# A change to a kernel

A Trainium2 kernel in raw Bass. Each change is traced through the code before it is run; then its result is given, and at the end why.

## The inputs

From the reference program:

~~~python
kernel_name = 'mk_conv_attn_hybrid_d4_conv_nchw512_r4_a5e32b'
~~~

The reference program's inputs, by name, type and shape:

~~~text
x: float32 [4, 128, 16, 16]
L0_conv_norm_gamma: float32 [128]
L0_conv_norm_beta: float32 [128]
L0_conv_wq: float32 [128, 128]
L0_conv_bq: float32 [128]
L0_conv_wk: float32 [128, 128]
L0_conv_bk: float32 [128]
L0_conv_wv: float32 [128, 128]
L0_conv_bv: float32 [128]
L0_conv_wp: float32 [128, 128]
L0_conv_bp: float32 [128]
L1_conv_squeeze_w: float32 [16, 128]
L1_conv_squeeze_b: float32 [16]
L1_conv_expand1x1_w: float32 [64, 16]
L1_conv_expand1x1_b: float32 [64]
L1_conv_expand3x3_w: float32 [64, 16, 3, 3]
L1_conv_expand3x3_b: float32 [64]
L2_attn_Wq: float32 [128, 128]
L2_attn_Wk: float32 [128, 128]
L2_attn_Wv: float32 [128, 128]
L2_attn_Wo: float32 [128, 128]
L2_ffn_weight: float32 [128, 128]
L2_ffn_bias: float32 [128]
L3_attn_W_K: float32 [8, 16, 128]
L3_attn_W_Q: float32 [8, 16, 128]
L3_attn_W_V: float32 [8, 16, 128]
L3_attn_W_O: float32 [128, 128]
L3_ffn_W_router: float32 [128, 8]
L3_ffn_W1: float32 [8, 128, 512]
L3_ffn_b1: float32 [8, 512]
L3_ffn_W2: float32 [8, 512, 128]
L3_ffn_b2: float32 [8, 128]
~~~

## The kernel

This version passes the check below. Parts that the changes do not touch are left out, as marked.

~~~python
from contextlib import ExitStack
import concourse.bass as bass
from concourse import mybir
ALU = mybir.AluOpType
ACT = mybir.ActivationFunctionType
AX = mybir.AxisListType
F32 = mybir.dt.float32
BF16 = mybir.dt.bfloat16
F32R = mybir.dt.float32r
U32 = mybir.dt.uint32
C = 128
B, HH, WW = 4, 16, 16
LANES = 2
T = HH * WW
TT = T // 128
NT = B * TT
# ... lines 17 to 22 left out
E, HID = 8, 512
HC = HID // 128
UNITS = 6
TOK = B * T
BLOCKS = 2 * E
RING = 4
PIECES = 4
NEG = -1e30
ROUND = 1.5 * 2.0 ** 23
WIDTHS = dict(
# ... lines 33 to 39 stand in the diff
for _name, _width in WIDTHS.items():
    AT[_name] = _at
    _at += _width
PACKED = _at
FIRST = AT["wq"]
EARLY = AT["aq"]
GAMMA, BETA, BQ, BK, BV, BP, BSQ, BCONV = range(8)
def build(nc, x, packed, w1, w2, routes, out):
    with ExitStack() as ctx:
        attention_memory = ExitStack()
        def sb(name, shape, dt=F32, scope=ctx):
            return scope.enter_context(nc.sbuf_tensor(name, shape, dt))
        def each(name, shape, dt=F32, n=B, scope=ctx):
            return [sb(f"{name}{i}", shape, dt, scope) for i in range(n)]
        def sem(name):
            return ctx.enter_context(nc.semaphore(name))
        def sems(name, n=B):
            return [sem(f"{name}{i}") for i in range(n)]
        bank = [ctx.enter_context(nc.psum_tensor(f"bank{i}", [128, 512], F32)) for i in range(8)]
        two = [bank[4 * (n % 2) + 2 * (n // 2):][:2] for n in range(B)]
        lane = [bank[4 * (n % 2):][:4] for n in range(B)]
        h_bank = [lane[0][0], lane[0][1], lane[1][0], lane[1][1]]
        y_bank = [lane[0][3], lane[1][3]]
        r_bank = [h_bank[HC - 1], lane[0][2]]
        pk = sb("pk", [128, PACKED])
        def const(name, lo=0, hi=None):
            return pk[:, AT[name] + lo:AT[name] + (WIDTHS[name] if hi is None else hi)]
        def vec(i):
            return pk[:, AT["vecs"] + i:AT["vecs"] + i + 1]
        ident = const("ident")
        ident_bf = const("ident_bf").bitcast(BF16)
        neghalf = sb("neghalf", [128, B])
        idle_work = sb("idle_work", [128, 512], BF16)
        bq_scaled = sb("bq_scaled", [128, 1])
        w_fold = sb("w_fold", [128, 128])
        b_fold = sb("b_fold", [128, 1])
        w_sum = sb("w_sum", [128, 2])
# ... lines 77 to 82 stand in the diff
        gsq = sb("gsq", [128, B])
        gve = sb("gve", [128, B])
        grstd = sb("grstd", [128, B])
        ga = sb("ga", [128, B])
        gb = sb("gb", [128, B])
        stats = each("stats", [128, TT, 9])
        mv = each("mv", [128, TT, 2])
        rstd = each("rstd", [128, TT])
# ... lines 91 to 93 left out
        t = each("t", [128, TT, 128])
        ht = each("ht", [128, TT, 128])
        hT = each("hT", [128, T])
        fy = each("fy", [128, TT, 128], n=2)
        fz = each("fz", [128, TT, 128], n=2)
        vh = each("vh", [128, TT, 2 * (HG * HP + HD)])
        lg = sb("lg", [128, NT, E])
        top = sb("top", [128, NT, 8])
        topi = sb("topi", [128, NT, 8], U32)
        topf = sb("topf", [128, NT, 2])
        gap = sb("gap", [128, NT])
        den = sb("den", [128, NT])
        gate = sb("gate", [128, NT, 2])
        oneh = sb("oneh", [128, NT, E])
# ... lines 108 to 132 left out
        rb = each("rb", [128, TT, HEADS, HD], n=2, scope=attention_memory)
        rT = each("rT", [128, T], n=2, scope=attention_memory)
        attnT = each("attnT", [128, TT, 128], n=2, scope=attention_memory)
# ... lines 136 to 139 left out
        hb = each("hb", [128, HC, 512], n=2)
        hhi = each("hhi", [128, HC, 512], F32R, n=2)
        hlo = each("hlo", [128, HC, 512], F32R, n=2)
        sb("outputs_of_attention", [128, 3 * 1024])
        yc = each("yc", [128, 512], n=2)
        comb_b = each("comb_b", [128, 512], n=RING)
        combT = sb("combT", [E, TOK])
        group_in = sem("group_in")
        consts_in, consts2_in, out_stored = (sem(n) for n in ("consts_in", "consts2_in", "out_stored"))
        x_in = sems("x_in")
        idle_work_ready = sem("idle_work_ready")
        w_in = sems("w_in", 2)
# ... lines 152 to 157 stand in the diff
            fold_full, fold_ready, x1_ready = (sem(n) for n in (
                "qk_full", "v_full", "qk_ready", "v_ready", "s0_full", "max0_ready", "exp0_done", "p0_ready",
# ... lines 160 to 167 stand in the diff
        kM_ready, kM2_ready, av_ready = (sems(n, LANES) for n in ("kM_ready", "kM2_ready", "av_ready"))
        mixed, rb_ready, rT_full, rT_ready, attn_ready, wo_full, t_ready = (
            sems(n, LANES) for n in ("mixed", "rb_ready", "rT_full", "rT_ready", "attn_ready", "wo_full", "t_ready"))
        unseen_zeroed = sems("unseen_zeroed")
        s_full, max_ready, exp_done, pT_full, pT_ready = (
            sems(n) for n in ("s_full", "max_ready", "exp_done", "pT_full", "pT_ready"))
        ffn_full, ffn_copied, quantized, ffn_step, x3_ready = (
            sems(n, LANES) for n in ("ffn_full", "ffn_copied", "quantized", "ffn_step", "x3_ready"))
        lg_full, lg_ready = (sems(n, LANES) for n in ("lg_full", "lg_ready"))
        xlo_ready = sem("xlo_ready")
        gap_ready, exp_gap, comb_ready, combT_full, combT_ready, routes_stored = (
            sem(n) for n in ("gap_ready", "exp_gap", "comb_ready", "combT_full", "combT_ready", "routes_stored"))
        comb_in = sems("comb_in", RING)
        w_upper, w_ready = sem("w_upper"), sem("w_ready")
        h_full, h_ready, hlo_ready = sem("h_full"), sem("h_ready"), sem("hlo_ready")
        hhi_ready = [sem("hhi_even_ready"), sem("hhi_odd_ready")]
        y_full, yc_ready, acc_ready = sem("y_full"), sem("yc_ready"), sem("acc_ready")
        A_WQ, A_WK, A_WV, A_WO = ([const(f"{layer}{n}") for layer in "ac"] for n in "qkvo")
        A_MASK = [[const(f"{kind}{i}").bitcast(BF16) for i in range(TT)] for kind in ("band", "causal")]
        PAIRS = ((0, 1), (2, 3))
        LANE_NORMS = ((0, 0), (0, 1), (1, 0), (2, 0), (1, 1), (2, 1), (3, 0), (3, 1))
        LAST_NORM, LAST_ROUTES = 2, 6
# ... lines 190 to 195 stand in the diff
            return (a, n - LANES) if n >= LANES else (a - 1, n + LANES)
        def later(a, n):
            return (a, n + LANES) if n < LANES else (a + 1, n - LANES)
        def norm_bank(j, n):
            return (two[n][0], lane[n][2], lane[n][0], lane[n][2])[j]
        def logits_at(n):
            return lane[n][2][:, 0:TT * E]
# ... lines 203 to 227 left out
        def tiles(ap):
            return ap.rearrange("q (i c) -> q i c", i=TT)
        block = ctx.enter_context(nc.Block())
        @block.sync
        def _(sp):
            for n in range(B - 1):
                sp.dma_start(xs[n][:, :], x[n]).then_inc(x_in[n], 16)
            sp.dma_start(pk[:, FIRST:EARLY], packed[:, FIRST:EARLY]).then_inc(consts_in, 16)
            sp.dma_start(pk[:, EARLY:PACKED], packed[:, EARLY:PACKED]).then_inc(consts2_in, 16)
# ... lines 237 to 251 left out
            for h in range(2):
# ... lines 253 to 256 left out
                for blk in range(h * E, (h + 1) * E):
# ... lines 258 to 260 left out
                sp.wait_ge(acc_ready, h * E + E)
# ... lines 262 to 267 left out
        def _(pool):
            G = nc.gpsimd
            G.memset(neghalf[:, :], -0.5).then_inc(pool_pre, 1)
            for n in range(B):
                G.memset(stats[n][:, :, 6:8], 0.0)
                G.memset(stats[n][:, :, 8:9], 128 * 1e-5)
                G.memset(spad[n][:, :, :], 0.0).then_inc(pool_pre, 1)
                G.memset(vh[n][:, :, :], 0.0).then_inc(pool_pre, 1)
            pool.wait_ge(pool_pre, 1 + 2 * B)
# ... lines 277 to 284 stand in the diff
                y, z = fy[l], fz[l]
                G.tensor_tensor(z[:, :, :], z[:, :, :], y[:, :, :], ALU.subtract).then_inc(ffn_step[l], 1)
                pool.wait_ge(ffn_step[l], 2 * done + 1)
                G.tensor_tensor(z[:, :, :], z[:, :, :], y[:, :, :], ALU.add).then_inc(ffn_step[l], 1)
                pool.wait_ge(ffn_step[l], 2 * done + 2)
                G.tensor_tensor(t[n][:, :, :], t[n][:, :, :], z[:, :, :], ALU.add).then_inc(x3_ready[l], 1)
            def lower_tokens(n):
                cols = slice(n * T, (n + 1) * T)
                pool.wait_ge(lnT_ready[n % 2], normed(3, n))
                G.tensor_tensor(xlo[:, cols], hT[n][:, :], xhi[:, cols].bitcast(F32), ALU.subtract
                                ).then_inc(xlo_ready, 1)
            def masked_keys(a, n):
                pool.wait_ge(k_parts_ready[n % 2], passed(a, n) + 1)
                for h in range(HG, HEADS):
                    last = G.tensor_scalar(kM[n % 2][:, h, :], k_parts[n % 2][:, h // HG, :].bitcast(F32),
                                           const("headmask", h, h + 1), 1.0, ALU.mult, ALU.mult)
                last.then_inc(kM2_ready[n % 2], 1)
            for j in range(2):
                for p, ns in enumerate(PAIRS):
                    pool.wait_ge(ve_ready, 2 * j + p + 1)
                    of = slice(ns[0], ns[-1] + 1)
                    G.tensor_tensor(grstd[:, of], gve[:, of], neghalf[:, of], ALU.pow).then_inc(rstd_ready, 1)
            def zero_unseen(n):
                pool.wait_ge(pT0_full, n + 1)
                G.memset(prob[n][:, 0:2, :].rearrange("q b (h k) -> q (b h) k", k=T)[:, :, 0:BAND_FROM], 0.0
                         ).then_inc(unseen_zeroed[n], 1)
            def split_weights(e, i):
# ... lines 312 to 316 left out
                G.tensor_copy(w_hi[e][:, layer, cols], w_raw[e % 2][:, layer, cols]).then_inc(w_upper, 1)
                pool.wait_ge(w_upper, e * PIECES + i + 1)
                G.tensor_tensor(w_lo[e][:, layer, cols], w_raw[e % 2][:, layer, cols],
                                w_hi[e][:, layer, cols].bitcast(F32), ALU.subtract).then_inc(w_ready, 1)
                pool.wait_ge(w_ready, e * PIECES + i + 1)
            def binarized_weight():
                pool.wait_ge(w_mean_read, 1)
                fw = const("fw")
                G.tensor_scalar(w_less[:, :], fw, w_mean[:, 0:1], 1.0, ALU.is_lt, ALU.mult).then_inc(w_eff_step, 1)
                G.tensor_scalar(w_eff[:, :], fw, w_mean[:, 0:1], 1.0, ALU.is_gt, ALU.mult).then_inc(w_eff_step, 1)
                pool.wait_ge(w_eff_step, 2)
                G.tensor_tensor(w_eff[:, :], w_eff[:, :], w_less[:, :], ALU.subtract).then_inc(w_eff_step, 1)
                pool.wait_ge(w_eff_step, 3)
                G.tensor_tensor(w_eff[:, :], w_eff[:, :], fw, ALU.subtract).then_inc(w_eff_step, 1)
                pool.wait_ge(w_eff_step, 4)
                G.tensor_tensor(w_eff[:, :], w_eff[:, :], fw, ALU.add).then_inc(w_eff_step, 1)
                pool.wait_ge(w_eff_step, 5)
                G.tensor_scalar(w_eff[:, :], w_eff[:, :], w_mean[:, 1:2], 1.0, ALU.mult, ALU.mult
                                ).then_inc(w_eff_ready, 1)
            for n in range(B):
                zero_unseen(n)
            power(0, 0)
            power(0, 1)
            power(0, 2)
# ... lines 341 to 347 stand in the diff
            split_weights(0, 2)
            split_weights(0, 3)
            split_weights(1, 0)
# ... lines 351 to 353 left out
            split_weights(2, 0)
            split_weights(2, 1)
            masked_keys(0, 2)
# ... lines 357 to 388 stand in the diff
            masked_keys(1, 2)
            power(3, 1)
            power(3, 0)
            after_norm(3, 0)
            after_norm(3, 1)
# ... lines 394 to 415 left out
        def _(act):
            act.dma_start(pk[:, 0:FIRST], packed[:, 0:FIRST]).then_inc(group_in, 16)
            act.dma_start(xs[B - 1][:, :], x[B - 1]).then_inc(x_in[B - 1], 16)
            act.wait_ge(group_in, 16)
            nc.scalar.activation(bq_scaled[:, :], vec(BQ), ACT.Copy, scale=float(C) ** -0.5).then_inc(act_pre, 1)
            act.wait_ge(act_pre, 1)
            act.wait_ge(pool_pre, 1 + 2 * B)
            def copy(dst, src, scale=1.0):
                return nc.scalar.activation(dst, src, ACT.Copy, scale=scale)
            def turned(j, n):
                act.wait_ge(lnT_full[n % 2], normed(j, n))
                if j == 3:
                    copy(xhi[:, n * T:(n + 1) * T], norm_bank(j, n)[:, 0:T])
# ... lines 429 to 434 stand in the diff
                     ).then_inc(k_hi_ready[n % 2], 1)
            def upper_queries(a, n):
                act.wait_ge(aq_full[n % 2], passed(a, n) + 1)
                if passed(a, n):
                    b, m = earlier(a, n)
                    act.wait_ge(s_full[m], (b + 1) * UNITS)
                copy(q_hi[n % 2][:, :, :], lane[n][0][:, :].rearrange("r (g t) -> r g t", g=2), float(HD) ** -0.5
                     ).then_inc(q_hi_ready[n % 2], 1)
            def masked_keys(a, n, pair):
                act.wait_ge(k_parts_ready[n % 2], passed(a, n) + 1)
                for h in unit_heads(n, 2 * pair):
                    last = copy(kM[n % 2][:, h, :], k_parts[n % 2][:, 0, :].bitcast(F32),
                                const("headmask", h, h + 1))
# ... lines 448 to 461 left out
            def probs_turned(a, n, u):
                act.wait_ge(pT_full[n], a * UNITS + u + 1)
                if u >= 2:
                    act.wait_ge(mixed[n % 2], passed(a, n) * UNITS + u - 1)
                copy(probT[n][:, u % 2, :], lane[n][2][:, :]).then_inc(pT_ready[n], 1)
# ... lines 467 to 470 left out
            def turn_routes(h):
                act.wait_ge(combT_full, h + 1)
                copy(combT[:, h * 512:(h + 1) * 512], r_bank[h][0:E, :]).then_inc(combT_ready, 1)
            def hidden(blk, chunks=range(HC)):
# ... lines 475 to 477 left out
                for j in chunks:
                    act.wait_ge(h_full, blk * HC + j + 1)
# ... lines 480 to 485 left out
            def inverse_sums_turned(a, n):
                act.wait_ge(rT_full[n % 2], passed(a, n) + 1)
                copy(rT[n % 2][:, :], lane[n][2][:, 0:T]).then_inc(rT_ready[n % 2], 1)
            def first_queries(n):
                act.wait_ge(qk_full, n + 1)
                nc.scalar.activation(q[n][:, :], two[n][0][:, 0:T], ACT.Identity, bias=bq_scaled[:, :],
                                     scale=float(C) ** -0.5).then_inc(qk_ready, 1)
# ... lines 493 to 503 left out
            def first_probs_turned(n):
                act.wait_ge(pT0_full, n + 1)
                copy(probT[n][:, 0, :], two[n][1][:, :]).then_inc(pT0_ready, 1)
# ... lines 507 to 511 left out
            def squeezed(n):
                act.wait_ge(sq_full, n + 1)
                for g in range(2):
                    last = nc.scalar.activation(
                        spad[n][32 * g:32 * g + 32, 1:HH + 1, 2 - g:2 - g + WW],
                        two[n][1][32 * g:32 * g + 32, 0:T].rearrange("c (y x) -> c y x", y=HH), ACT.Relu,
                        bias=vec(BSQ)[32 * g:32 * g + 32, :])
                last.then_inc(spad_ready, 1)
            def convolved(n):
                act.wait_ge(conv_full, n + 1)
                nc.scalar.activation(conv_out[n][:, :], two[n][0][:, 0:T], ACT.Relu, bias=vec(BCONV)
# ... lines 523 to 534 left out
            first_exps(2)
            first_probs_turned(0)
            first_probs_turned(1)
# ... lines 538 to 543 stand in the diff
            convolved(1)
            squeezed(2)
            squeezed(3)
# ... lines 547 to 571 left out
            exps(0, 1, 4)
            probs_turned(0, 1, 3)
            exps(0, 0, 5)
# ... lines 575 to 580 stand in the diff
            inverse_sums_turned(0, 0)
            masked_keys(0, 3, 0)
            inverse_sums_turned(0, 1)
# ... lines 584 to 694 left out
        def _(pe):
            mm = nc.tensor.matmul
            def group_stats(j, p):
                pe.wait_ge(cs_ready, 2 * j + p + 1)
                ns = PAIRS[p]
# ... lines 700 to 706 stand in the diff
                if j == 2:
# ... lines 708 to 714 stand in the diff
                last.then_inc(lnT_full[n % 2], 1)
# ... lines 716 to 731 stand in the diff
                    pe.wait_ge(exp_done[m], (b + 1) * UNITS)
                for g in range(2):
                    last = mm(lane[n][1][:, g * T:(g + 1) * T], A_WK[a][:, g * 128:(g + 1) * 128], hT[n][:, :],
                              start=True, stop=True)
                last.then_inc(ak_full[n % 2], 1)
            def project_queries(a, n):
                pe.wait_ge(lnT_ready[n % 2], normed(2 * a, n))
                if passed(a, n):
                    b, m = earlier(a, n)
                    pe.wait_ge(exp_done[m], b * UNITS + UNITS - 1)
                for g in range(2):
                    last = mm(lane[n][0][:, g * T:(g + 1) * T], A_WQ[a][:, g * 128:(g + 1) * 128], hT[n][:, :],
                              start=True, stop=True)
                last.then_inc(aq_full[n % 2], 1)
            def values(a, n):
                pe.wait_ge(k_parts_ready[n % 2], passed(a, n) + 1)
                for i in range(TT):
                    last = mm(lane[n][1][:, i * 128:(i + 1) * 128], hT[n][:, i * 128:(i + 1) * 128], A_WV[a],
                              start=True, stop=True)
                last.then_inc(atv_full[n % 2], 1)
            def scores(a, n, u):
                if u == 0:
                    pe.wait_ge(q_lo_ready[n % 2], passed(a, n) + 1)
                if u in (0, 1):
                    pe.wait_ge(kM_ready[n % 2], 2 * passed(a, n) + u + 1)
                if u == SECOND_HALF:
                    pe.wait_ge(kM2_ready[n % 2], passed(a, n) + 1)
                if u == 1:
                    pe.wait_ge(av_ready[n % 2], passed(a, n) + 1)
# ... lines 761 to 765 left out
                dst = lane[n][u % 2][:, :].rearrange("q (h k) -> q h k", k=width)
                g = heads[0] // HG
                for part in (q_hi, q_lo):
                    mm(dst[:, :, keys], part[n % 2][:, g, i * 128:(i + 1) * 128],
                       kM[n % 2][:, heads[0]:heads[-1] + 1, keys],
                       start=(part is q_hi), stop=False, skip_group_check=True)
                seen = slice(128, T) if (a, i) == (1, 1) else keys
                dst = dst[:, :, seen]
                mask = A_MASK[a][i][:, seen].unsqueeze(1).to_broadcast(list(dst.shape))
                mm(dst, ident_bf, mask, start=False, stop=True, skip_group_check=True).then_inc(s_full[n], 1)
            def turn_probs(a, n, u):
# ... lines 777 to 780 left out
                elif p:
                    pe.wait_ge(t_ready[n % 2], p)
                if u == 1:
                    j = (0, 1, 1, 3)[p]
                    pe.wait_ge(lnT_ready[n % 2], normed(j, other(n)))
                    if j:
                        pe.wait_ge((ffn_copied if j == 1 else lg_ready)[n % 2], other(n) // 2 + 1)
# ... lines 788 to 791 left out
            def mix(a, ns, u):
                for n in ns:
# ... lines 794 to 799 left out
                    if u == 0 and not p:
                        pe.wait_ge(ln_ve[n % 2], normed(0, other(n)))
# ... lines 802 to 815 left out
            def turn_inverse_sums(a, n):
                pe.wait_ge(rb_ready[n % 2], passed(a, n) + 1)
# ... lines 818 to 822 left out
            def project_out(a, n):
                pe.wait_ge(attn_ready[n % 2], passed(a, n) + 1)
# ... lines 825 to 836 left out
            def hidden(blk, chunks=range(HC)):
# ... lines 838 to 843 left out
                for j in chunks:
                    if blk >= 1:
                        pe.wait_ge(h_ready, (blk - 1) * HC + j + 1)
                        if j % 2 == 0:
                            pe.wait_ge(hhi_ready[0], (blk - 1) * HC // 2 + j // 2 + 1)
# ... lines 849 to 855 left out
                    mm(h_bank[j][:, :], w_lo[e][:, 0, chunk], xhi[:, cols], start=False, stop=True).then_inc(h_full, 1)
            def down(blk, part=0, cols=slice(0, 512)):
# ... lines 858 to 860 left out
                for j in range(HC):
                    chunk = slice(j * 128, (j + 1) * 128)
                    pe.wait_ge(hhi_ready[j % 2], blk * HC // 2 + j // 2 + 1)
                    mm(sums, w_hi[e][:, 1, chunk], hhi[blk % 2][:, j, cols], start=(j == 0), stop=False)
                    mm(sums, w_lo[e][:, 1, chunk], hhi[blk % 2][:, j, cols], start=False, stop=False)
                    pe.wait_ge(hlo_ready, blk * HC + j + 1)
# ... lines 867 to 869 left out
            def keep_clock(free, times):
                for _ in range(times):
                    mm(free, idle_work[:, 0:128], idle_work[:, 0:free.shape[1]], start=True, stop=True)
            def first_project(n):
                pe.wait_ge(hn_ready, n + 1)
                mm(two[n][0][:, 0:T], const("wq"), hn[n][:, :], start=True, stop=True)
                mm(two[n][0][:, T:2 * T], const("wk"), hn[n][:, :], start=True, stop=True).then_inc(qk_full, 1)
# ... lines 877 to 888 left out
            def first_turn(n):
                pe.wait_ge(p0_ready, n + 1)
                pe.wait_ge(v_ready, n + 1)
                for kt in range(TT):
                    for i in range(TT):
                        last = nc.tensor.transpose(
                            two[n][1][:, kt * T + i * 128:kt * T + (i + 1) * 128],
                            prob[n][:, 0, i * T + kt * 128:i * T + (kt + 1) * 128], ident)
                last.then_inc(pT0_full, 1)
            def first_mix(n):
                pe.wait_ge(pT0_ready, n + 1)
                for kt in range(TT):
                    last = mm(two[n][0][:, 0:T], v0[n][:, kt * 128:(kt + 1) * 128],
                              probT[n][:, 0, kt * T:(kt + 1) * T], start=(kt == 0), stop=(kt == TT - 1))
                last.then_inc(av0_full, 1)
            def fold():
                mm(two[1][1][:, 0:128], const("wv"), const("wp"), start=True, stop=True)
                mm(two[1][1][:, 128:129], const("wp"), vec(BV), start=True, stop=True).then_inc(fold_full, 1)
            def turn_tokens(n):
                pe.wait_ge(x2_ready, n + 1)
                for i in range(TT):
                    last = nc.tensor.transpose(two[n][1][:, i * 128:(i + 1) * 128],
                                               x1[n][:, i * 128:(i + 1) * 128], ident)
# ... lines 912 to 921 stand in the diff
                last.then_inc(conv_full, 1)
            def weight_means():
                pe.wait_ge(w_sums_ready, 1)
                mm(two[0][1][:, 8:10], const("mean"), w_sum[:, :], start=True, stop=True).then_inc(w_means_ready, 1)
            rest_a = two[3][1][:, :]
            rest_b = two[0][0][:, :]
            pe.wait_ge(idle_work_ready, 1)
            keep_clock(rest_a, 8)
            pe.wait_ge(group_in, 16)
            group_stats(0, 0)
            keep_clock(rest_a, 5)
            group_stats(0, 1)
            keep_clock(rest_a, 1)
# ... lines 935 to 951 left out
            first_mix(1)
            first_turn(2)
            weight_means()
# ... lines 955 to 962 stand in the diff
            convolve(0)
            convolve(1)
            squeeze(2)
# ... lines 966 to 1004 left out
            scores(0, 1, 5)
            turn_probs(0, 1, 3)
            turn_probs(0, 0, 4)
# ... lines 1008 to 1013 stand in the diff
            turn_probs(0, 1, 5)
            turn_inverse_sums(0, 0)
# ... lines 1016 to 1175 left out
        def _(dve):
# ... lines 1177 to 1187 left out
            def first_stats(j, n, src):
                if j == 0:
                    dve.wait_ge(x_in[n], 16)
                else:
                    dve.wait_ge(x1_ready, n + 1)
                done[n] = mark(V.bn_stats(stats[n][:, 0, 0:6], src[n][:, :]))
            def group_moments(j, p):
# ... lines 1195 to 1201 left out
                V.tensor_tensor(cmv[:, of, 1], cmv[:, of, 1], csq[:, of], ALU.add).then_inc(cs_ready, 1)
# ... lines 1203 to 1210 left out
            def norm_variance(ns):
# ... lines 1212 to 1216 left out
                for n in ns:
# ... lines 1218 to 1220 left out
                    last.then_inc(ln_ve[n % 2], 1)
            def norm(j, n):
                dve.wait_ge(ln_rstd[n % 2], normed(j, n))
                for i in range(TT):
                    last = V.tensor_scalar(ht[n][:, i, :], t[n][:, i, :], mv[n][:, i, 0:1], rstd[n][:, i:i + 1],
                                           ALU.subtract, ALU.mult)
                last.then_inc(ln_h[n % 2], 1)
            def lower_keys(a, n):
                dve.wait_ge(k_hi_ready[n % 2], passed(a, n) + 1)
                low = k_parts[n % 2][64:128, :, :]
                V.tensor_tensor(low, lane[n][1][64:128, :].rearrange("r (g t) -> r g t", g=2), low.bitcast(F32),
                                ALU.subtract).then_inc(k_parts_ready[n % 2], 1)
            def lower_queries(a, n):
                dve.wait_ge(q_hi_ready[n % 2], passed(a, n) + 1)
                V.scalar_tensor_tensor(q_lo[n % 2][:, :, :], lane[n][0][:, :].rearrange("r (g t) -> r g t", g=2),
                                       float(HD) ** -0.5, q_hi[n % 2][:, :, :].bitcast(F32), ALU.mult, ALU.subtract
                                       ).then_inc(q_lo_ready[n % 2], 1)
            def masked_keys(a, n, pair):
                dve.wait_ge(k_parts_ready[n % 2], passed(a, n) + 1)
# ... lines 1240 to 1242 left out
                V.tensor_tensor(kM[n % 2][:, heads, :],
                                k_parts[n % 2][:, 0:1, :].bitcast(F32).to_broadcast(shape),
                                const("headmask")[:, heads].unsqueeze(2).to_broadcast(shape), ALU.mult
                                ).then_inc(kM_ready[n % 2], 1)
            def copy_values(a, n):
                dve.wait_ge(atv_full[n % 2], passed(a, n) + 1)
                halves = vh[n][:, :, :].rearrange("k t (g x) -> k (t g) x", g=2)[:, :, 0:HG * HP]
                V.tensor_copy(halves.rearrange("k s (r p) -> k s r p", p=HP)[:, :, :, 0:HD],
                              lane[n][1][:, 0:T].rearrange("k (s r d) -> k s r d", r=HG, d=HD)).then_inc(av_ready[n % 2], 1)
            def largest(a, n, u):
                dve.wait_ge(s_full[n], a * UNITS + u + 1)
                heads = unit_heads(n, u)
                V.tensor_reduce(negmax[n][:, unit_query(u), heads[0]:heads[-1] + 1],
                                lane[n][u % 2][:, :].rearrange("q (h k) -> q h k", h=len(heads))[:, :, unit_keys(a, u)],
# ... lines 1257 to 1269 left out
            def gates(h):
                of = slice(h * NT // 2, (h + 1) * NT // 2)
                shape = [128, NT // 2, E]
                def wide(ap):
                    return ap.unsqueeze(2).to_broadcast(shape)
                iota = const("iota").unsqueeze(1).to_broadcast(shape)
# ... lines 1276 to 1278 left out
                step(V.tensor_tensor(gate[:, of, 1], gap[:, of], gate[:, of, 0], ALU.mult))
                V.tensor_tensor(comb[:, of, :], iota, wide(topf[:, of, 0]), ALU.is_equal)
                step(V.tensor_tensor(oneh[:, of, :], iota, wide(topf[:, of, 1]), ALU.is_equal))
                V.tensor_tensor(comb[:, of, :], comb[:, of, :], wide(gate[:, of, 0]), ALU.mult)
                step(V.tensor_tensor(oneh[:, of, :], oneh[:, of, :], wide(gate[:, of, 1]), ALU.mult))
                V.tensor_tensor(comb[:, of, :], comb[:, of, :], oneh[:, of, :], ALU.add).then_inc(comb_ready, 1)
            def split_hidden(blk, chunks=range(HC)):
# ... lines 1286 to 1290 left out
                for j in chunks:
                    dve.wait_ge(h_ready, blk * HC + j + 1)
                    if j % 2 == 1:
                        V.tensor_copy(hhi[blk % 2][:, j, :], hb[blk % 2][:, j, :]).then_inc(hhi_ready[1], 1)
                    dve.wait_ge(hhi_ready[j % 2], blk * HC // 2 + j // 2 + 1)
                    V.tensor_tensor(hlo[blk % 2][:, j, :], hb[blk % 2][:, j, :], hhi[blk % 2][:, j, :].bitcast(F32),
                                    ALU.subtract).then_inc(hlo_ready, 1)
            def copy_probs(a, n, u):
                dve.wait_ge(pT_full[n], a * UNITS + u + 1)
                if u >= 2:
                    dve.wait_ge(mixed[n % 2], passed(a, n) * UNITS + u - 1)
# ... lines 1302 to 1309 stand in the diff
            def inverse_sums(a, n):
                dve.wait_ge(exp_done[n], (a + 1) * UNITS)
                step(V.reciprocal(rinv[n][:, :, :], sums[n][:, :, :]))
                V.tensor_copy(rb[n % 2][:, :, :, :], rinv[n][:, :, :].unsqueeze(3).to_broadcast([128, TT, HEADS, HD])
                              ).then_inc(rb_ready[n % 2], 1)
            def normalize(a, n):
                dve.wait_ge(rT_ready[n % 2], passed(a, n) + 1)
                dve.wait_ge(mixed[n % 2], (passed(a, n) + 1) * UNITS)
                V.tensor_tensor(attnT[n % 2][:, :, :], lane[n][3][:, 0:T].rearrange("d (n q) -> d n q", n=TT),
                                rT[n % 2][:, :].rearrange("d (n q) -> d n q", n=TT), ALU.mult).then_inc(attn_ready[n % 2], 1)
            def add_attention(a, n):
                l, p = n % 2, passed(a, n)
                dve.wait_ge(wo_full[l], p + 1)
                V.tensor_tensor(t[n][:, :, :], tiles(lane[n][2][:, 0:T]), t[n][:, :, :], ALU.add
                                ).then_inc(t_ready[l], 1)
                dve.wait_ge(t_ready[l], p + 1)
            def quantize(n):
                dve.wait_ge(ffn_copied[n % 2], n // 2 + 1)
                y, z = fy[n % 2], fz[n % 2]
                step(V.tensor_scalar(z[:, :, :], y[:, :, :], -1.0, 1.0, ALU.max, ALU.min))
                step(V.tensor_scalar(z[:, :, :], z[:, :, :], 7.0, ROUND, ALU.mult, ALU.add))
                V.tensor_scalar(z[:, :, :], z[:, :, :], ROUND, 1.0 / 7.0,
                                ALU.subtract, ALU.mult).then_inc(quantized[n % 2], 1)
            def logits(n):
                dve.wait_ge(lg_full[n % 2], n // 2 + 1)
                V.tensor_copy(lg[:, n * TT:(n + 1) * TT, :],
                              logits_at(n).rearrange("q (i e) -> q i e", i=TT)).then_inc(lg_ready[n % 2], 1)
# ... lines 1337 to 1344 left out
            def normed_input(n):
                dve.wait_ge(dve_step, done[n])
                V.tensor_scalar(hn[n][:, :], xs[n][:, :], ga[:, n:n + 1], gb[:, n:n + 1],
                                ALU.mult, ALU.subtract).then_inc(hn_ready, 1)
            def first_values(n):
                dve.wait_ge(v_full, n + 1)
                V.tensor_copy(v0[n][:, :], two[n][1][:, 0:T]).then_inc(v_ready, 1)
# ... lines 1352 to 1362 left out
            def first_residual(n):
                dve.wait_ge(av0_full, n + 1)
                V.scalar_tensor_tensor(x1[n][:, :], two[n][0][:, 0:T], b_fold[:, :], xs[n][:, :], ALU.add, ALU.add
                                       ).then_inc(x1_ready, 1)
            def normed_residual(n):
                dve.wait_ge(rstd_ready, 2 + n // 2 + 1)
                V.tensor_scalar(hn[n][:, :], x1[n][:, :], gmv[:, n, 0:1], grstd[:, n:n + 1],
                                ALU.subtract, ALU.mult).then_inc(hn_ready, 1)
# ... lines 1371 to 1375 left out
            def weight_means():
                dve.wait_ge(w_means_ready, 1)
                V.tensor_copy(w_mean[:, :], two[0][1][:, 8:10]).then_inc(w_mean_read, 1)
            def squeezed(n):
# ... lines 1380 to 1382 left out
                V.tensor_scalar(spad[n][64:96, 1:HH + 1, 0:WW],
                                two[n][1][64:96, 0:T].rearrange("c (y x) -> c y x", y=HH), vec(BSQ)[64:96, :], 0.0,
                                ALU.add, ALU.max).then_inc(spad2_ready, 1)
            def second_residual(n):
                dve.wait_ge(conv_ready, n + 1)
                V.tensor_tensor(x1[n][:, :], x1[n][:, :], conv_out[n][:, :], ALU.add).then_inc(x2_ready, 1)
# ... lines 1389 to 1450 left out
            norm(0, 0)
            second_residual(3)
            norm(0, 1)
# ... lines 1454 to 1464 left out
            largest(0, 1, 0)
            largest(0, 1, 1)
            largest(0, 0, 1)
# ... lines 1468 to 1475 stand in the diff
            largest(0, 0, 4)
            largest(0, 1, 4)
            copy_probs(0, 0, 2)
# ... lines 1479 to 1495 left out
            largest(0, 3, 0)
            add_attention(0, 1)
            copy_values(0, 3)
# ... lines 1499 to 1509 stand in the diff
            quantize(1)
            add_bias(0)
            largest(0, 2, 3)
            quantize(0)
            largest(0, 3, 4)
            largest(0, 3, 5)
            quantized_variance(1)
# ... lines 1517 to 1524 stand in the diff
            inverse_sums(0, 2)
            lower_keys(1, 1)
# ... lines 1527 to 1535 left out
            largest(1, 1, 0)
            add_attention(0, 3)
            add_attention(0, 2)
# ... lines 1539 to 1549 stand in the diff
            quantize(3)
            largest(1, 1, 4)
            add_bias(2)
            largest(1, 0, 3)
            quantize(2)
            quantized_variance(3)
            largest(1, 1, 5)
# ... lines 1557 to 1565 stand in the diff
            lower_keys(1, 3)
            lower_keys(1, 2)
            masked_keys(1, 2, 0)
# ... lines 1569 to 1582 left out
            norm(3, 1)
# ... lines 1584 to 1586 left out
            norm(3, 0)
# ... lines 1588 to 1609 left out
            def weigh(blk, cols=slice(0, 512), part=0):
                dve.wait_ge(y_full, blk + 1 + part)
                dve.wait_ge(comb_in[blk % RING], 16 * (blk // RING + 1))
                V.scalar_tensor_tensor(yc[blk % 2][:, cols], y_bank[(blk + part) % 2][:, cols],
                                       const("b2", blk % E, blk % E + 1), comb_b[blk % RING][:, cols],
                                       ALU.add, ALU.mult).then_inc(yc_ready, 1)
            def add_up(blk, cols=slice(0, 512), weighed=0):
                dve.wait_ge(yc_ready, weighed or blk + 1)
                h = blk // E
                if blk % E == 0:
                    for l in range(LANES):
                        dve.wait_ge(lnT_ready[l], normed(3, 2 * h + l))
                sums_at = acc[:, h * 512 + cols.start:h * 512 + cols.stop]
                V.tensor_tensor(sums_at, sums_at, yc[blk % 2][:, cols], ALU.add).then_inc(acc_ready, 1)
# ... lines 1624 to 1646 left out
def kernel(**inputs):
# ... lines 1648 to 1669 left out
    qi = np.arange(128)[:, None]
    ki = np.arange(256)[None, :]
    def bf16_pairs(v):
        bits = v.astype(f32).view(np.uint32)
        return ((bits + 0x7FFF + ((bits >> 16) & 1)) >> 16).astype(np.uint16).view(f32)
    def mask(valid):
        return bf16_pairs(np.where(valid, 0.0, NEG))
    band = [(ki <= qi + 128 * i) & (ki > qi + 128 * i - 64) for i in range(2)]
    causal = [ki <= qi + 128 * i for i in range(2)]
    ch = np.arange(128)
    parts = dict(
        group=(ch[:, None] // 4 == ch[None, :] // 4).astype(f32) * f32(0.25), vecs=vecs,
        wq=a["L0_conv_wq"].T, wk=a["L0_conv_wk"].T, wv=a["L0_conv_wv"],
        ident=np.eye(128, dtype=f32), wp=a["L0_conv_wp"].T,
        squeeze=squeeze, conv=conv.reshape(128, 384),
        aq=twice(a["L2_attn_Wq"].T), ak=twice(a["L2_attn_Wk"].T), av=a["L2_attn_Wv"].T,
        ao=paired_rows(a["L2_attn_Wo"].T),
        ident_bf=bf16_pairs(np.eye(128)), band0=mask(band[0][:, 0:128]), band1=mask(band[1]),
        fw=a["L2_ffn_weight"], fb=np.tile(a["L2_ffn_bias"][None, :], (128, 2)),
        mean=np.full((128, 128), 1.0 / C / C, f32),
        cq=twice(a["L3_attn_W_Q"].reshape(128, 128).T), ck=twice(a["L3_attn_W_K"].reshape(128, 128).T),
# ... lines 1691 to 1696 stand in the diff
    assert list(parts) == list(WIDTHS)
    packed = np.concatenate([np.ascontiguousarray(parts[n]) for n in parts], axis=1)
    arrays = {
        "x": np.ascontiguousarray(a["x"].reshape(B, C, T)), "packed": packed,
        "w1": np.ascontiguousarray(a["L3_ffn_W1"]), "w2": np.ascontiguousarray(a["L3_ffn_W2"]),
# ... lines 1702 to 1704 left out
    out = nc.dram_tensor("out", (B, C, T), F32, kind="ExternalOutput").ap()
    routes = nc.dram_tensor("routes", (E, TOK), F32, kind="Internal").ap()
    build(nc, *ins, routes, out)
    r = run_bass_kernel_spmd(nc, [arrays], core_ids=[0])
    return r.results[0]["out"].reshape(B, C, HH, WW)
~~~

## The check

Each version is built for the chip and then run in the instruction-level simulator with its race detector on. The run must end, and the outputs must be finite and agree with the reference within bounds. A version can fail by a data race, a semaphore race, a deadlock, NaN or inf, wrong values, a read of memory that it has not written, or a refusal by the build. The simulator fills memory that was never written with NaN and refuses most reads of bytes that still belong to an earlier tile.

## Change 1, to the kernel above

~~~diff
--- before.py
+++ after.py
@@ -33,7 +33,7 @@
     group=128, vecs=8, wq=128, wk=128, wv=128, ident=128, wp=128, squeeze=96, conv=3 * 128,
     aq=256, ak=256, av=128, ao=128, ident_bf=64, band0=64, band1=128, fw=128, fb=256, mean=128,
     cq=256, ck=256, cv=128, co=128, causal0=64, causal1=128, headmask=8, router=8,
-    iota=8, b1=E * HC, b2=E,
+    centre=128, iota=8, b1=E * HC, b2=E,
 )
 AT = {}
 _at = 0
@@ -77,6 +77,7 @@
         w_mean = sb("w_mean", [128, 2])
         w_less = sb("w_less", [128, 128])
         w_eff = sb("w_eff", [128, 128])
+        w_eff_centred = sb("w_eff_centred", [128, 128])
         cmv = sb("cmv", [128, B, 2])
         csq = sb("csq", [128, B])
         gmv = sb("gmv", [128, B, 2])
@@ -152,6 +153,8 @@
         dve_step, pool_pre, act_pre = sem("dve_step"), sem("pool_pre"), sem("act_pre")
         w_sums_ready, w_means_ready, w_eff_ready = sem("w_sums_ready"), sem("w_means_ready"), sem("w_eff_ready")
         w_mean_read, w_eff_step = sem("w_mean_read"), sem("w_eff_step")
+        centre_full, centred, w_eff_full, w_eff_centred_ready = (
+            sem(n) for n in ("centre_full", "centred", "w_eff_full", "w_eff_centred_ready"))
         cs_ready, gs_ready, ve_ready, rstd_ready, hn_ready = (
             sem(n) for n in ("cs_ready", "gs_ready", "ve_ready", "rstd_ready", "hn_ready"))
         qk_full, v_full, qk_ready, v_ready, s0_full, max0_ready, exp0_done, p0_ready, pT0_full, pT0_ready, av0_full, \
@@ -160,8 +163,8 @@
                 "pT0_full", "pT0_ready", "av0_full", "fold_full", "fold_ready", "x1_ready"))
         sq_full, spad_ready, spad2_ready, conv_full, conv_ready, x2_ready, tok_full = (
             sem(n) for n in ("sq_full", "spad_ready", "spad2_ready", "conv_full", "conv_ready", "x2_ready", "tok_full"))
-        ln_ve, ln_rstd, ln_h, lnT_full, lnT_ready = (
-            sems(n, LANES) for n in ("ln_ve", "ln_rstd", "ln_h", "lnT_full", "lnT_ready"))
+        ln_ve, ln_rstd, ln_h, ln_diag, lnT_full, lnT_ready = (
+            sems(n, LANES) for n in ("ln_ve", "ln_rstd", "ln_h", "ln_diag", "lnT_full", "lnT_ready"))
         ak_full, aq_full, k_hi_ready, q_hi_ready, k_parts_ready, q_lo_ready, atv_full = (
             sems(n, LANES) for n in (
                 "ak_full", "aq_full", "k_hi_ready", "q_hi_ready", "k_parts_ready", "q_lo_ready", "atv_full"))
@@ -190,6 +193,12 @@
         LAST_PARTS = (slice(0, 384), slice(384, 512))
         def normed(j, n):
             return LANE_NORMS.index((j, n // LANES)) + 1
+        NORMED_HERE = ((0, 0), (3, 0), (3, 1))
+        SCALED_IN_TURN = ((0, 1), (2, 0), (2, 1))
+        def written(j, n):
+            return NORMED_HERE.index((j, n // LANES)) + 1
+        def scaled(j, n):
+            return SCALED_IN_TURN.index((j, n // LANES)) + 1
         def passed(a, n):
             return a * (B // LANES) + n // LANES
         def earlier(a, n):
@@ -277,8 +286,13 @@
             def power(j, n):
                 pool.wait_ge(ln_ve[n % 2], normed(j, n))
                 G.tensor_tensor(rstd[n][:, :], mv[n][:, :, 1], neghalf[:, 0:TT], ALU.pow).then_inc(ln_rstd[n % 2], 1)
+            def scales(j, n):
+                pool.wait_ge(ln_rstd[n % 2], normed(j, n))
+                for i in range(TT):
+                    last = G.tensor_scalar(ht[n][:, i, :], ident, rstd[n][:, i:i + 1], 1.0, ALU.mult, ALU.mult)
+                last.then_inc(ln_diag[n % 2], 1)
             def after_norm(j, n):
-                pool.wait_ge(ln_h[n % 2], normed(j, n))
+                pool.wait_ge(ln_h[n % 2], written(j, n))
             def add_quantized(n):
                 l, done = n % 2, n // 2
                 pool.wait_ge(quantized[l], done + 1)
@@ -341,7 +355,8 @@
             power(0, 3)
             masked_keys(0, 0)
             masked_keys(0, 1)
-            after_norm(0, 3)
+            scales(0, 2)
+            scales(0, 3)
             binarized_weight()
             split_weights(0, 0)
             split_weights(0, 1)
@@ -357,32 +372,28 @@
             masked_keys(0, 3)
             power(1, 1)
             power(1, 0)
-            after_norm(1, 0)
-            after_norm(1, 1)
             split_weights(2, 2)
             split_weights(2, 3)
             add_quantized(1)
             add_quantized(0)
             power(2, 1)
+            scales(2, 1)
             power(2, 0)
-            after_norm(2, 0)
-            after_norm(2, 1)
+            scales(2, 0)
             split_weights(3, 0)
             split_weights(3, 1)
             masked_keys(1, 1)
             masked_keys(1, 0)
             power(1, 3)
             power(1, 2)
-            after_norm(1, 2)
-            after_norm(1, 3)
             split_weights(3, 2)
             split_weights(3, 3)
             add_quantized(3)
             add_quantized(2)
             power(2, 3)
+            scales(2, 3)
             power(2, 2)
-            after_norm(2, 2)
-            after_norm(2, 3)
+            scales(2, 2)
             split_weights(4, 0)
             split_weights(4, 1)
             masked_keys(1, 3)
@@ -429,6 +440,17 @@
                 if j == 3:
                     copy(acc[:, n * T:(n + 1) * T], norm_bank(j, n)[:, T:2 * T])
                 copy(hT[n][:, :], norm_bank(j, n)[:, 0:T]).then_inc(lnT_ready[n % 2], 1)
+            def centred_weights():
+                act.wait_ge(centre_full, 1)
+                copy(pk[:, AT["aq"]:AT["av"]], two[0][0][:, :]).then_inc(centred, 1)
+                act.wait_ge(centre_full, 2)
+                copy(pk[:, AT["cq"]:AT["cv"]], two[1][0][:, :]).then_inc(centred, 1)
+                act.wait_ge(centre_full, 3)
+                copy(const("av"), two[3][1][:, 0:128])
+                copy(const("cv"), two[3][1][:, 128:256]).then_inc(centred, 1)
+            def centred_ffn_weight():
+                act.wait_ge(w_eff_full, 1)
+                copy(w_eff_centred[:, :], lane[1][3][:, T:T + 128]).then_inc(w_eff_centred_ready, 1)
             def upper_keys(a, n):
                 act.wait_ge(ak_full[n % 2], passed(a, n) + 1)
                 copy(k_parts[n % 2][:, :, :], lane[n][1][:, :].rearrange("r (g t) -> r g t", g=2)
@@ -538,6 +560,7 @@
             first_exps(3)
             first_probs_turned(2)
             first_probs_turned(3)
+            centred_weights()
             squeezed(0)
             squeezed(1)
             convolved(0)
@@ -575,6 +598,7 @@
             upper_queries(0, 3)
             exps(0, 1, 5)
             upper_keys(0, 2)
+            centred_ffn_weight()
             probs_turned(0, 0, 5)
             upper_keys(0, 3)
             probs_turned(0, 1, 5)
@@ -700,7 +724,12 @@
                 mm(two[ns[0]][1][:, 0:4], const("group"), cmv[:, ns[0]:ns[-1] + 1, :],
                    start=True, stop=True).then_inc(gs_ready, 1)
             def turn(j, n):
-                pe.wait_ge(ln_h[n % 2], normed(j, n))
+                if j == 1:
+                    pe.wait_ge(t_ready[n % 2], passed(0, n) + 1)
+                elif (j, n // 2) in SCALED_IN_TURN:
+                    pe.wait_ge(ln_diag[n % 2], scaled(j, n))
+                else:
+                    pe.wait_ge(ln_h[n % 2], written(j, n))
                 if (j, n // 2) in ((0, 1), (1, 0), (1, 1), (3, 0)):
                     b, m = {0: (0, n - 2), 1: later(0, n), 3: (1, n + 2)}[j]
                     pe.wait_ge(pT_ready[m], b * UNITS + 1)
@@ -708,7 +737,13 @@
                     b, m = earlier(1, n)
                     pe.wait_ge(exp_done[m], b * UNITS + UNITS - 1)
                 for i in range(TT):
-                    last = nc.tensor.transpose(norm_bank(j, n)[:, i * 128:(i + 1) * 128], ht[n][:, i, :], ident)
+                    dst = norm_bank(j, n)[:, i * 128:(i + 1) * 128]
+                    if j == 1:
+                        last = nc.tensor.transpose(dst, t[n][:, i, :], ident)
+                    elif (j, n // 2) in SCALED_IN_TURN:
+                        last = mm(dst, t[n][:, i, :], ht[n][:, i, :], start=True, stop=True)
+                    else:
+                        last = nc.tensor.transpose(dst, ht[n][:, i, :], ident)
                     if j == 3:
                         last = nc.tensor.transpose(norm_bank(j, n)[:, T + i * 128:T + (i + 1) * 128], t[n][:, i, :],
                                                    ident)
@@ -716,16 +751,32 @@
             def product(j, n):
                 pe.wait_ge(lnT_ready[n % 2], normed(j, n))
                 if j == 1:
-                    pe.wait_ge(w_eff_ready, 1)
+                    pe.wait_ge(w_eff_centred_ready, 1)
                 for i in range(TT):
                     if j == 1:
                         last = mm(lane[n][2][:, T + i * 128:T + (i + 1) * 128], hT[n][:, i * 128:(i + 1) * 128],
-                                  w_eff[:, :], start=True, stop=True)
+                                  w_eff_centred[:, :], start=True, stop=True)
                     else:
                         last = mm(logits_at(n)[:, i * E:(i + 1) * E], hT[n][:, i * 128:(i + 1) * 128],
                                   const("router"), start=True, stop=True)
                 last.then_inc((ffn_full if j == 1 else lg_full)[n % 2], 1)
+            def centre_first():
+                pe.wait_ge(x1_ready, 1)
+                mm(two[0][0][:, :], const("centre"), pk[:, AT["aq"]:AT["av"]], start=True, stop=True
+                   ).then_inc(centre_full, 1)
+            def centre_rest():
+                pe.wait_ge(x1_ready, 2)
+                mm(two[1][0][:, :], const("centre"), pk[:, AT["cq"]:AT["cv"]], start=True, stop=True
+                   ).then_inc(centre_full, 1)
+                mm(two[3][1][:, 0:128], const("centre"), const("av"), start=True, stop=True)
+                mm(two[3][1][:, 128:256], const("centre"), const("cv"), start=True, stop=True
+                   ).then_inc(centre_full, 1)
+            def centre_ffn_weight():
+                pe.wait_ge(w_eff_ready, 1)
+                mm(lane[1][3][:, T:T + 128], const("centre"), w_eff[:, :], start=True, stop=True,
+                   skip_group_check=True).then_inc(w_eff_full, 1)
             def project_keys(a, n):
+                pe.wait_ge(centred, 3)
                 pe.wait_ge(lnT_ready[n % 2], normed(2 * a, n))
                 if passed(a, n):
                     b, m = earlier(a, n)
@@ -912,10 +963,14 @@
                 last.then_inc(tok_full, 1)
             def squeeze(n):
                 pe.wait_ge(hn_ready, B + n + 1)
+                if n == 3:
+                    pe.wait_ge(centred, 3)
                 mm(two[n][1][0:96, 0:T], const("squeeze"), hn[n][:, :], start=True, stop=True).then_inc(sq_full, 1)
             def convolve(n):
                 pe.wait_ge(spad_ready, n + 1)
                 pe.wait_ge(spad2_ready, n + 1)
+                if n < 2:
+                    pe.wait_ge(centred, n + 1)
                 for dy in range(3):
                     last = mm(two[n][0][:, 0:T], const("conv")[0:96, dy * 128:(dy + 1) * 128],
                               spad[n][:, dy:dy + HH, 1:1 + WW], start=(dy == 0), stop=(dy == 2))
@@ -955,8 +1010,9 @@
             first_turn(3)
             first_mix(2)
             first_mix(3)
+            centre_first()
             group_stats(1, 0)
-            keep_clock(rest_a, 6)
+            centre_rest()
             squeeze(0)
             group_stats(1, 1)
             squeeze(1)
@@ -1008,6 +1064,7 @@
             project_queries(0, 3)
             turn_probs(0, 1, 4)
             project_keys(0, 2)
+            centre_ffn_weight()
             turn_probs(0, 0, 5)
             mix(0, PAIRS[0], 3)
             project_keys(0, 3)
@@ -1302,8 +1359,12 @@
                 V.tensor_copy(probT[n][:, u % 2, :], lane[n][2][:, :]).then_inc(pT_ready[n], 1)
             def add_bias(n):
                 dve.wait_ge(ffn_full[n % 2], n // 2 + 1)
-                V.tensor_tensor(fy[n % 2][:, :, :], tiles(lane[n][2][:, T:2 * T]), tiles(const("fb")),
-                                ALU.add).then_inc(ffn_copied[n % 2], 1)
+                dve.wait_ge(ln_rstd[n % 2], normed(1, n))
+                for i in range(TT):
+                    last = V.scalar_tensor_tensor(
+                        fy[n % 2][:, i, :], lane[n][2][:, T + i * 128:T + (i + 1) * 128], rstd[n][:, i:i + 1],
+                        const("fb", i * 128, (i + 1) * 128), ALU.mult, ALU.add)
+                last.then_inc(ffn_copied[n % 2], 1)
             def quantized_variance(n):
                 dve.wait_ge(x3_ready[n % 2], n // 2 + 1)
                 norm_variance([n])
@@ -1468,8 +1529,6 @@
             copy_probs(0, 0, 0)
             largest(0, 0, 2)
             copy_probs(0, 1, 0)
-            norm(0, 2)
-            norm(0, 3)
             largest(0, 1, 2)
             largest(0, 1, 3)
             largest(0, 0, 3)
@@ -1499,11 +1558,9 @@
             norm_variance([1])
             add_attention(0, 0)
             largest(0, 3, 1)
-            norm(1, 1)
             norm_variance([0])
             largest(0, 2, 1)
             largest(0, 2, 2)
-            norm(1, 0)
             largest(0, 3, 2)
             add_bias(1)
             largest(0, 3, 3)
@@ -1517,8 +1574,6 @@
             largest(0, 2, 4)
             largest(0, 2, 5)
             quantized_variance(0)
-            norm(2, 1)
-            norm(2, 0)
             copy_probs(0, 3, 4)
             inverse_sums(0, 3)
             copy_probs(0, 2, 4)
@@ -1539,11 +1594,9 @@
             norm_variance([3])
             copy_values(1, 0)
             largest(1, 1, 1)
-            norm(1, 3)
             norm_variance([2])
             largest(1, 0, 1)
             largest(1, 1, 2)
-            norm(1, 2)
             largest(1, 0, 2)
             add_bias(3)
             largest(1, 1, 3)
@@ -1557,9 +1610,7 @@
             largest(1, 0, 4)
             largest(1, 0, 5)
             quantized_variance(2)
-            norm(2, 3)
             copy_probs(1, 1, 4)
-            norm(2, 2)
             inverse_sums(1, 1)
             copy_probs(1, 0, 4)
             inverse_sums(1, 0)
@@ -1691,6 +1742,7 @@
         cv=a["L3_attn_W_V"].reshape(128, 128).T, co=paired_rows(a["L3_attn_W_O"].T),
         causal0=mask(causal[0][:, 0:128]), causal1=mask(causal[1]),
         headmask=(ch[:, None] % 64 // HD == np.arange(HEADS)[None, :] % HG).astype(f32), router=a["L3_ffn_W_router"],
+        centre=(np.eye(128) - 1.0 / C).astype(f32),
         iota=np.tile(np.arange(8, dtype=f32)[None, :], (128, 1)),
         b1=a["L3_ffn_b1"].reshape(E * HC, 128).T, b2=a["L3_ffn_b2"].T,
     )
~~~

### Trace

1. The diff, in order.
- `WIDTHS` and `parts` gain `centre=128` between router and iota. SBUF gains `w_eff_centred` [128,128].
- New semaphores: `centre_full`, `centred`, `w_eff_full`, `w_eff_centred_ready`, `ln_diag`. New indices: `written`, `scaled`.
- Pool: `scales` writes `ht`; `after_norm` counts with `written` and most of its calls go.
- ACT: `centred_weights` copies two[0][0], two[1][0], two[3][1] into pk; `centred_ffn_weight` copies lane[1][3] columns 256:384.
- PE: `turn` reads t raw for j=1, and multiplies by `ht` for the scaled norms; `product` uses `w_eff_centred`; `centre_first`, `centre_rest`, `centre_ffn_weight` are new; waits on `centred` appear in `project_keys`, `squeeze`, `convolve`; one `keep_clock` goes.
- DVE: `add_bias` scales by rstd; the `norm` calls for (0,2..3), (1,*), (2,*) go.

2. Arithmetic. `centre` is I − 1/128, symmetric, so `mm(.., centre, W)` gives W with the channel mean of each column removed. `mm(dst, t, ht)` with `ht` = ident·rstd gives t.T with each token column scaled. (t·rstd)(centre·W) equals the normalised product. For j=1 raw t goes in, and rstd multiplies in `add_bias` before the bias. Norm (0,0) is centred already, and centring twice changes nothing. The order of `parts` equals that of `WIDTHS`.

3. Counts. `LANE_NORMS` gives (0,0)=1, (0,1)=2, (1,0)=3, (2,0)=4, (1,1)=5, (2,1)=6. Lane 0 sees scales(0,2), scales(2,0), scales(2,2), so `ln_diag` reaches 1, 2, 3, equal to `scaled`. `ln_h` gets (0,0), then the two j=3 norms: 1, 2, 3, equal to `written`. `t_ready` for j=1 needs passed(0,n)+1, 1 then 2, which `add_attention(0,n)` supplies.

4. Does `scales(2,0)` overwrite `ht[0]` while PE still reads it for turn(0,0)? `power(2,0)` waits `ln_ve`, behind `x3_ready`, `quantized`, `ffn_copied` and `ffn_full` from product(1,0), issued after that turn. The Trainium skill's TensorE page states that matmuls start and complete in program order. Closed. Likewise rstd: `add_bias` reads it before `ffn_copied`, and power(2,n) comes later in the same chain.

5. Is t stable for turn(1,n)? The next writer is `add_quantized`, behind `ffn_copied`, after that turn's product. Closed by the same chain.

6. `centre_first`: banks are two[0]=0,1; two[1]=4,5; two[2]=2,3; two[3]=6,7. Bank 0 was read by `first_residual(0)`, which raises `x1_ready` to 1; PE waits for it. `centre_rest` waits for 2, covering bank 4. Bank 7 was last read by `first_probs_turned(3)`; `first_mix(3)` has waited `pT0_ready` 4. Were the weights loaded? PE passed `weight_means`, whose `mean` lies in the same second load and whose `w_sums_ready` depends on `fw` from it; the DVE wait itself is in left-out lines. ACT overwrites pk only after `centre_full`, when PE has read it. `convolve(0)` waits `centred` 1, `convolve(1)` 2, `squeeze(3)` 3, which frees banks 0, 4 and 7. The waits form no cycle, since `x1_ready` does not need `centred_weights`.

7. `centre_ffn_weight` writes bank 7 (lane[1][3]), columns 256:384, with `start=True`. `normalize` shows lane[1][3][:, 0:T] holds the mix sums for lane 1. Does the start clear bits of an open sum? The mix flags are left out. The call falls just before `mix(0, PAIRS[0], 3)`, the place where a head half would change if SECOND_HALF is 3; that constant is left out, so this stays unsettled.

8. Next question: is bank 7 idle on PE while ACT reads it? ACT runs `act.wait_ge(w_eff_full, 1)` and `copy(w_eff_centred[:, :], lane[1][3][:, T:T + 128])`, 128 partitions of bank 7. PE after the producing matmul runs `turn_probs(0, 0, 5)`, then `mix(0, PAIRS[0], 3)`, which for n=1 writes bank 7, columns 0:256. What could hold that mix until the copy is over?
- `w_eff_centred_ready` is awaited only in `product` with j=1, not in `mix`, whose body the diff leaves unchanged.
- The mix needs unit 3 of lane 1 turned, `pT_ready[1]` = 4. ACT's `probs_turned(0, 1, 3)` raises it, and stands before `upper_queries(0, 3)`, `upper_keys(0, 2)` and `centred_ffn_weight()`. So that wait can be met before the copy starts.
- `turn_probs(0, 0, 5)` needs exps(0,0,5), also earlier on ACT.
- The first ACT step after the copy is `probs_turned(0, 0, 5)`, which serves unit 5, and then `upper_keys(0, 3)`, which needs `project_keys(0, 3)`, issued after the mix. Were the mix to wait on the latter, PE and ACT would lock.

No printed line orders the copy before the mix. The hidden waits in `mix` predate the new semaphores and cannot name them.

9. Do disjoint columns save it? The PSUM page of the Trainium skill says that two engines on one bank and 32-partition quadrant at once collide, reads and disjoint columns included, and that colliding reads return wrong data. ACT reads all four quadrants, so whichever half the mix writes, they share quadrants. The bytes differ, so only the bank rule applies. The gap is four transposes plus lane 0's mix, so the overlap depends on when ACT reaches its copy; ACT may be late behind `exps(0, 1, 5)` and `upper_keys(0, 2)`.

10. Legality elsewhere: `scales` on Pool touches SBUF only; `add_bias` has one PSUM tensor input; the matmuls are 512 fp32 columns at most. Growth is 1 KiB per partition.

11. Weighing. Counts, algebra and early bank reuse hold. The new PSUM read of bank 7 is handed to ACT with no return wait before PE writes the bank again in mix unit 3. The forecast is a race reported as a PSUM bank conflict between ACT's `centred_ffn_weight` and PE's mix. A lesser doubt is the cleared accumulation bits of step 7, which would show as wrong values.

Verdict before the run: it fails with a data race (chance of passing: 27 in 100).

### Result

The version failed with a data race.

~~~text
PsumBankConflict: PSUM bank conflict (core 0): Activation READ(bank7) and the earlier PE WRITE(bank7) both use PSUM bank 7, partitions 0-31, and nothing orders them: the earlier instruction is PE instruction #233 and engine Activation is only synchronized with PE instructions through #224.
Prior Instruction I-1475 :  PE Matmult out=[dt.float32@bank7_set:[[512, 32], [1, 128]]] in=[dt.float32@probT1_set+512:[[1024, 128], [1, 128]], dt.float32@vh1_set+128:[[576, 128], [1, 32]]] start_tensor_calc=False stop_tensor_calc=False tile_size=(128, 32) tile_position=(0, 0) 
Current Instruction I-603 : ACT Activation wait:S[w_eff_full]>=1 out=[dt.float32@w_eff_centred_set:[[128, 128], [1, 128]]] in=[dt.float32@bank7_set+256:[[512, 128], [1, 128]], 0, 1, 0] func=ActivationFunctionType.Copy  update:S[w_eff_centred_ready]++1
~~~

## Trying a fix

Step 8 found it: PE #233, the write into `bank7`, is lane 1's part of `mix(0, PAIRS[0], 3)`, and nothing orders it against ACT's `bank7_set+256` read. #233 has `start_tensor_calc=False`, so step 7's clearing is likely real; another bank cures both.

~~~diff
--- before.py
+++ after.py
@@ -451,5 +451,5 @@
             def centred_ffn_weight():
                 act.wait_ge(w_eff_full, 1)
-                copy(w_eff_centred[:, :], lane[1][3][:, T:T + 128]).then_inc(w_eff_centred_ready, 1)
+                copy(w_eff_centred[:, :], lane[1][1][:, 0:128]).then_inc(w_eff_centred_ready, 1)
             def upper_keys(a, n):
                 act.wait_ge(ak_full[n % 2], passed(a, n) + 1)
@@ -774,6 +774,6 @@
             def centre_ffn_weight():
                 pe.wait_ge(w_eff_ready, 1)
-                mm(lane[1][3][:, T:T + 128], const("centre"), w_eff[:, :], start=True, stop=True,
-                   skip_group_check=True).then_inc(w_eff_full, 1)
+                pe.wait_ge(exp_done[1], UNITS)
+                mm(lane[1][1][:, 0:128], const("centre"), w_eff[:, :], start=True, stop=True).then_inc(w_eff_full, 1)
             def project_keys(a, n):
                 pe.wait_ge(centred, 3)
@@ -1065,7 +1065,8 @@
             turn_probs(0, 1, 4)
             project_keys(0, 2)
-            centre_ffn_weight()
             turn_probs(0, 0, 5)
             mix(0, PAIRS[0], 3)
+            centre_ffn_weight()
+            pe.wait_ge(w_eff_centred_ready, 1)
             project_keys(0, 3)
             turn_probs(0, 1, 5)
~~~

Bank 5 is free once `exp_done[1]` reaches 6, and `project_keys(0, 3)` rewrites it only after the copy. Bank 7 keeps its sums and bits. ACT now holds `probs_turned(0, 0, 5)` until after mix unit 3; that mix should need only unit 3's turned probabilities, copied earlier, so a cycle is unlikely. The larger risk is a hidden wait, or rounding of the reordered normalisation near a quantisation step. Chance of passing: 71 in 100.

The patched version passed the check.

The pass confirms that no bank conflict or deadlock remains, and that the outputs agree; it was not run on a chip. The patch cures the fault: `centre_ffn_weight` writes bank 5 after `exp_done[1]`, and `project_keys(0, 3)` waits for the copy. It gives up overlap: ACT's copy now waits behind mix unit 3. The forecast's view of that mix's waits was a guess at left-out lines. The cleared bits of bank 7 stay unproven.

## Why change 1 failed

The rule that decides goes by bank and 32-partition quadrant, not by bytes: it stands in the message and on the PSUM page of the Trainium skill. Before the change, the printed reader of `lane[1][3]` in this phase was `normalize`, which waits until `mixed` counts all `UNITS` mixes, so no printed read fell between two of them.

If the two accesses overlap on a chip, the run is harmed: that page gives `PSUM_COLLISION`, status 1004 and wrong data for colliding reads.

The trace in hindsight. Step 8 decided it, by finding that no wait returns from the copy to the mix; step 9 supplied the quadrant rule. One detail of step 8 is false: `scores` takes one query tile `i` per unit, so the mix of unit 3 writes 128 columns of bank 7 for lane 1 and not "columns 0:256". The verdict does not turn on it.

Some details rested on left-out bodies, among them in step 8 `pT_ready[1]` = 4 as the mix's wait, and in step 9 "four transposes".

Step 7's doubt stays open. The mix matmul that the message prints does not start a group, so the centring matmul's `start=True` may have cleared the bits of open sums in bank 7; no run compared the values with that alone left in. The patched version lacks it: its `start=True` goes to bank 5, after the last scores of image 1's first attention there have been read.

To carry over. When a change borrows unused columns of a PSUM bank whose other columns another job accumulates into, find the waits that put each of that job's matmuls wholly before or wholly after the read of the borrowed columns; disjoint columns do not separate two engines in one bank and quadrant.
